# A change to a kernel

A Trainium2 kernel in raw Bass. Each change is traced through the code before it is run; then its result is given, and at the end why.

## The inputs

From the reference program:

~~~python
kernel_name = 'mk_hybrid_d1_jaxref_r8_4687b9'
~~~

The reference program's inputs, by name, type and shape:

~~~text
L0_attn_a_inputs: float32 [2, 1024, 512]
L0_attn_a_conv_w: float32 [3, 512, 384]
L0_attn_a_conv_b: float32 [384]
L0_attn_a_wq: float32 [128, 16, 64]
L0_attn_a_bq: float32 [16, 64]
L0_attn_a_wk: float32 [128, 16, 64]
L0_attn_a_bk: float32 [16, 64]
L0_attn_a_wv: float32 [128, 16, 64]
L0_attn_a_bv: float32 [16, 64]
L0_attn_a_wo: float32 [16, 64, 128]
L0_attn_a_bo: float32 [128]
L0_attn_a_proj_w: float32 [128, 512]
L0_attn_a_proj_b: float32 [512]
L0_attn_b_weight_qkv: float32 [6144, 512]
L0_attn_b_weight_proj: float32 [512, 4096]
L0_ffn_gate_w: float32 [16, 512]
L0_ffn_u: float32 [896, 512]
L0_ffn_g: float32 [896, 512]
L0_ffn_d: float32 [512, 896]
~~~

## The kernel

This version passes the check below. Parts that the changes do not touch are left out, as marked.

~~~python
from contextlib import ExitStack
import concourse.bass as bass
from concourse import mybir
F32 = mybir.dt.float32
F32R = mybir.dt.float32r
BF16 = mybir.dt.bfloat16
ACT = mybir.ActivationFunctionType
ALU = mybir.AluOpType
AX_X = mybir.AxisListType.X
P = 128
SEQS, LEN, DM = 2, 1024, 512
TOK = SEQS * LEN
TILES = TOK // P
KT = DM // P
GROUP = 512
GT = GROUP // P
GROUPS = TOK // GROUP
ST = LEN // P
EPS = 1e-5
TAPS, W, HA, EA = 3, 128, 16, 64
PADDED = LEN + TAPS - 1
HEAD_TILES = HA * EA // P
HPS = 4
# ... lines 24 to 27 left out
HB, KVB, EB = 32, 8, 128
QPG = HB // KVB
ROWS_G = (QPG + 2) * EB
SCALE_B = EB ** -0.5
PIECES_B = 2 + 2 * QPG
RING_B = PIECES_B // 2
EXPERTS, INTER = 16, 56
FF = EXPERTS * INTER
FT = FF // P
# ... lines 37 to 39 left out
def product3(pe, out, w_hi, w_lo, x_hi, x_lo, first, last):
    pe.matmul(out, w_hi, x_hi, start=first, stop=False)
    pe.matmul(out, w_hi, x_lo, start=False, stop=False)
    return pe.matmul(out, w_lo, x_hi, start=False, stop=last)
# ... lines 44 to 46 left out
def pool_copy(pool, out, src, zero):
    return pool.tensor_tensor(out, src, zero, ALU.add)
def take_hi(act, hi, src):
    return act.activation(hi, src, ACT.Copy)
def take_lo(eng, lo, src, hi):
    return eng.tensor_tensor(lo, src, hi.bitcast(F32), ALU.subtract)
def conv_stage(nc, psum, sem, x_sb, ident, qkvT, prefetch, entry, dram):
    with ExitStack() as ctx:
        def buf(name, shape, dt=F32):
            return ctx.enter_context(nc.sbuf_tensor("c_" + name, shape, dt))
# ... lines 57 to 61 left out
        warm = buf("warm", [P, 1])
        w_hi = buf("w_hi", [P, TAPS * KT, 3 * W], F32R)
        w_lo = buf("w_lo", [P, TAPS * KT, 3 * W], F32R)
        conv_b = buf("b", [P, 3])
        eps = buf("eps", [P, 1])
# ... lines 67 to 70 left out
        xn = entry.xn
# ... lines 72 to 81 left out
        def at(t):
# ... lines 83 to 104 left out
        def _(pool):
# ... lines 106 to 111 left out
            for t in range(TAPS):
                pool.wait_ge(s["w_hi_ready"], t + 1)
                for k in range(KT) if t == 0 else [slice(0, KT)]:
                    part = slice(k, k + 1) if t == 0 else k
# ... lines 116 to 118 left out
        def _(dve):
# ... lines 120 to 126 left out
            def norm(t):
                if t % GT == 0:
                    g = t // GT
                    cols = slice(t, t + GT)
# ... lines 131 to 140 left out
            def low(t):
                dve.wait_ge(s["hi"], t + 1)
                cols = slice(at(t), at(t) + P)
# ... lines 144 to 155 left out
        def _(act):
# ... lines 157 to 159 left out
            def root(g):
                act.wait_ge(s["var"], GT * g + GT)
                cols = slice(GT * g, GT * g + GT)
# ... lines 163 to 168 left out
            def high_w(t):
                act.wait_ge(w_in[t], 16)
                take_hi(act, w_hi[:, KT * t:KT * (t + 1), :], w_raw[t]).then_inc(s["w_hi_ready"], 1)
# ... lines 172 to 189 left out
        def _(pe):
# ... lines 191 to 201 left out
            for c, (n, half, o) in enumerate(units):
# ... lines 203 to 205 left out
                for tap in range(TAPS):
# ... lines 207 to 213 left out
                    for k in range(KT):
# ... lines 215 to 217 left out
                        kk, cols = tap * KT + k, slice(o * W, (o + 1) * W)
# ... lines 219 to 224 left out
def attention_a_stage(nc, psum, sem, x_sb, ident, qkvT, pre, entry, dram):
    with ExitStack() as ctx:
        def buf(name, shape, dt=F32):
            return ctx.enter_context(nc.sbuf_tensor("a_" + name, shape, dt))
# ... lines 229 to 240 left out
        prob = buf("prob", [P, 4, HPS, P])
# ... lines 242 to 268 left out
        def _(act):
            act.wait_ge(pre["in"], pre["total"])
            def split(i, o):
                src = qkvT[:, o, ds(i * GROUP, GROUP)]
                take_hi(act, s_hi[:, o, :], src).then_inc(s["vhi"] if o == 2 else s["hi"], 1)
# ... lines 274 to 283 left out
            def group(i, last):
                for u in range(STEPS + DRAIN):
                    if u < STEPS:
                        act.wait_ge(s["vo_done"], STEPS * i + u + 1)
                        if u >= 4:
                            act.wait_ge(s["pv_done"], STEPS * i + u - 3)
                        act.activation(vo[:, u % 4, :], vo_ps[u % 2], ACT.Copy).then_inc(s["vo_ready"], 1)
                    if u in proj_at and not last:
                        q_out(i + 1, proj_at[u][0])
                    if TURN <= u < STEPS + TURN:
                        t = u - TURN
                        act.wait_ge(s["probs_turned"], STEPS * i + t + 1)
                        if t >= 2:
                            act.wait_ge(s["pv_done"], STEPS * i + t - 1)
                        act.activation(probT[:, t % 2, :], turn_ps[t % 2], ACT.Copy).then_inc(s["probT_ready"], 1)
                    if u < STEPS:
                        act.wait_ge(s["shift"], STEPS * i + u + 1)
                        if u >= 2:
                            act.wait_ge(s["rsum_ready"], STEPS * i + u - 1)
                        for m in range(HPS):
                            p = prob[:, u % 4, m, :]
                            act.activation(p, p, ACT.Exp, bias=shift[:, u % 2, m:m + 1], scale=SCALE_A,
                                           accum_out=sums[:, u % 2, m:m + 1]).then_inc(s["exp_done"], 1)
                    if u == STEPS - 3 and not last:
                        split(i + 1, 0)
                        split(i + 1, 1)
                    if u == STEPS + 1 and not last:
                        act.wait_ge(s["vo_done"], STEPS * i + STEPS)
                        split(i + 1, 2)
                    if u >= PV and is_block_end(u - PV):
                        b = (u - PV) // BLOCK_STEPS
                        act.wait_ge(s["pv_done"], STEPS * i + u - PV + 1)
                        if b >= 2:
                            act.wait_ge(s["y_done"], GT * i + b - 1)
                        act.activation(oT[:, b % 2, :], out_ps[b % 2][:, 0:P], ACT.Identity,
                                       bias=obias[:, 0:1]).then_inc(s["oT_ready"], 1)
                    if u in proj_at and not last:
                        q_out(i + 1, proj_at[u][2])
                    if u == GT + 2 and last:
                        entry.root(act, 0)
# ... lines 324 to 334 left out
        def _(dve):
# ... lines 336 to 339 left out
            def split(i, o):
                dve.wait_ge(s["vhi"] if o == 2 else s["hi"], i + 1 if o == 2 else 2 * i + o + 1)
                src = qkvT[:, o, ds(i * GROUP, GROUP)]
                take_lo(dve, s_lo[:, o, :], src, s_hi[:, o, :]).then_inc(s["vlo"] if o == 2 else s["lo"], 1)
# ... lines 344 to 348 left out
            def group(i, last):
                for u in range(STEPS + DRAIN + 1):
# ... lines 351 to 384 left out
                    if u > Y and is_block_end(u - Y - 1):
# ... lines 386 to 389 left out
                        xt = x_sb[:, ds(GT * i + b, 1), :]
                        dve.tensor_tensor(xt, xt, out_ps[b % 2].unsqueeze(1), ALU.add).then_inc(s["y_added"], 1)
# ... lines 392 to 415 left out
        def _(pe):
# ... lines 417 to 429 left out
            def project(i, n):
                w, t = n % 2, n // 2
                if n < 2:
                    pe.wait_ge(s["lo"], 2 * i + w + 1)
                elif n >= 4:
                    pe.wait_ge(s["kh"] if w else s["qh"], HEAD_TILES * i + t - 1)
                cols = slice(t * P, (t + 1) * P)
                product3(pe, proj_ps(n), wqk_hi[:, w, cols], wqk_lo[:, w, cols], s_hi[:, w, :], s_lo[:, w, :],
                         True, True).then_inc(s["projected"], 1)
            def group(i, last):
                for u in range(STEPS + DRAIN + 1):
                    if u < STEPS:
                        b, c = u // BLOCK_STEPS, u % BLOCK_STEPS
                        cols = slice(b * P, (b + 1) * P)
# ... lines 444 to 506 left out
        self.x_sb, self.dram = x_sb, dram
        self.raw = buf("f_raw", [P, 2, 3, DM])
        self.eps = buf("f_eps", [P, 1])
        self.cell = buf("f_cell", [P, 2])
# ... lines 511 to 514 left out
        self.xn = buf("f_xn", [P, GT, DM])
# ... lines 516 to 545 left out
def ffn_stage(nc, psum, entry, ident, dram, run, out, wsum, wv_in):
    s, raw, xn, x_sb = entry.s, entry.raw, entry.xn, entry.x_sb
    FIRST, LAST = GROUPS * run, GROUPS * run + GROUPS - 1
    PARTS = 3
# ... lines 550 to 552 left out
    with ExitStack() as ctx:
        def buf(name, shape, dt=F32):
            return ctx.enter_context(nc.sbuf_tensor(f"f{run}_{name}", shape, dt))
        w_hi = buf("w_hi", [P, FT, PARTS, DM], F32R)
        w_lo = buf("w_lo", [P, FT, PARTS, DM], F32R)
# ... lines 558 to 561 left out
        xT_hi = buf("xT_hi", [P, KT, GROUP], F32R)
        xT_lo = buf("xT_lo", [P, KT, GROUP], F32R)
# ... lines 564 to 579 left out
        def _(sp):
# ... lines 581 to 584 left out
            if wsum is not None:
# ... lines 586 to 588 left out
                with sp.Fori(1, KVB) as g:
                    sp.wait_ge(s["wsum"], g)
                    sp.dma_start(wp, dram["wpT"][ds(g, 1), :, :, :].rearrange("a p q n -> (a p) q n")).then_inc(s["wp_in"], 16)
# ... lines 592 to 594 left out
            if out is not None:
                out_tiles = out.rearrange("(t p) n -> p t n", p=P)
                with sp.Fori(FIRST, LAST) as i:
                    sp.wait_ge(s["y_added"], GT * i + GT)
                    group = ds(GT * (i - FIRST), GT)
                    sp.dma_start(out_tiles[:, group, :], x_sb[:, group, :]).then_inc(s["out"], 16)
                for t in range(GT):
                    sp.wait_ge(s["y_added"], GT * LAST + t + 1)
                    one = slice(TILES - GT + t, TILES - GT + t + 1)
                    sp.dma_start(out_tiles[:, one, :], x_sb[:, one, :]).then_inc(s["out"], 16)
                sp.wait_ge(s["out"], 16 * (GROUPS - 1 + GT))
        @block.gpsimd
        def _(pool):
            def low_w(j):
                for part in range(PARTS):
                    pool.wait_ge(s["w_hi"], W_BEFORE + PARTS * j + part + 1)
                    take_lo(pool, w_lo[:, j, part, :], raw[:, j % 2, part, :], w_hi[:, j, part, :]).then_inc(s["w_lo"], 1)
            def head_sum(g):
                wp = raw[:, :, :, :].rearrange("p a b n -> p (a b) n")
                pool.wait_ge(s["wp_in"], 16 * g + 16)
                pool.tensor_tensor(wp[:, 0:2, :], wp[:, 0:2, :], wp[:, 2:4, :], ALU.add).then_inc(s["wsum1"], 1)
                pool.wait_ge(s["wsum1"], g + 1)
                pool.tensor_tensor(wsum[:, ds(g, 1), :], wp[:, 0:1, :], wp[:, 1:2, :], ALU.add).then_inc(s["wsum"], 1)
            def group(i, first=False, sums=()):
                for j in range(FT):
                    if first and j + 2 < FT:
                        low_w(j + 2)
                    pool.wait_ge(s["h_hi"], FT * i + j + 1)
                    take_lo(pool, hT_lo[:, j % 3, :], hid[:, j % 2, :], hT_hi[:, j % 3, :]).then_inc(s["h_lo"], 1)
                    if wsum is not None and j in sums:
                        head_sum(3 * (i - 1) + sums.index(j))
# ... lines 626 to 635 left out
        def _(act):
            def high_w(j):
                act.wait_ge(*entry.landed(run, j))
                for part in range(PARTS):
                    take_hi(act, w_hi[:, j, part, :], raw[:, j % 2, part, :]).then_inc(s["w_hi"], 1)
# ... lines 641 to 644 left out
            def route(i):
                act.wait_ge(s["logitsT"], i + 1)
                act.activation(lgT[:, :], m_ps, ACT.Copy).then_inc(s["lgT"], 1)
# ... lines 648 to 654 left out
            def high(i, j):
# ... lines 656 to 658 left out
                take_hi(act, hT_hi[:, j % 3, :], hid[:, j % 2, :]).then_inc(s["h_hi"], 1)
            def main(i, last=False, first=False):
                for j in range(FT + 1):
                    if j < FT:
                        gate(i, j)
                    if j == 1:
                        act.wait_ge(s["wT_turned"], i + 1)
                        act.activation(wT[:, :], m_ps[0:2 * EXPERTS, :], ACT.Copy).then_inc(s["wT"], 1)
# ... lines 667 to 680 left out
            take_hi(act, r_hi[:, :, 0:EXPERTS], r_raw[:, :, :]).then_inc(s["consts"], 1)
# ... lines 682 to 686 left out
            act.activation(spread[:, :], spread_raw, ACT.Copy).then_inc(s["consts"], 1)
# ... lines 688 to 694 left out
        def _(dve):
            def low(i, t):
                dve.wait_ge(s["hi"], GT * i + t + 1)
                cols = slice(t * P, (t + 1) * P)
                take_lo(dve, xT_lo[:, :, cols], turn_ps[t].rearrange("p (k n) -> p k n", k=KT),
                        xT_hi[:, :, cols]).then_inc(s["lo"], 1)
            def gate_up(i, j):
                dve.wait_ge(s["silu"], FT * i + j + 1)
                dve.wait_ge(s["u_done"], FT * i + j + 1)
                dve.tensor_tensor(up[:, j % 2, :], silu[:, j % 2, :], u_ps, ALU.mult).then_inc(s["up"], 1)
            def weigh(i, j):
# ... lines 706 to 709 left out
                dve.tensor_tensor(hid[:, j % 2, :], up[:, j % 2, :], w_ps, ALU.mult).then_inc(s["hid"], 1)
            R_STEPS = 16
            def route(i):
                at = [0]
                def done(ins):
                    at[0] += 1
                    ins.then_inc(s["rstep"], 1)
                    dve.wait_ge(s["rstep"], R_STEPS * i + at[0])
# ... lines 718 to 744 left out
                dve.tensor_tensor(a, a, one1, ALU.mult).then_inc(s["routed2"], 1)
                dve.wait_ge(s["routed2"], 3 * i + 1)
                dve.tensor_tensor(a, a, wide(first), ALU.mult).then_inc(s["routed2"], 1)
# ... lines 748 to 751 left out
            def add(i, by_tile=False):
                if not by_tile:
                    dve.wait_ge(s["d_done"], FT * i + FT + D_BEFORE)
                for t in range(GT):
                    if by_tile:
                        dve.wait_ge(s["d_done"], FT * i + FT + D_BEFORE + t)
                    xt = entry.tile(i - FIRST, t)
                    dve.tensor_tensor(xt, xt, y_ps[t].unsqueeze(1), ALU.add).then_inc(s["y_added"], 1)
# ... lines 760 to 785 left out
            take_lo(dve, r_lo[:, :, 0:EXPERTS], r_raw[:, :, :], r_hi[:, :, 0:EXPERTS]).then_inc(s["consts"], 1)
# ... lines 787 to 795 left out
        def _(pe):
            def turn(i, t, first=False):
                pe.wait_ge(s["xn"], GT * i + t + 1)
# ... lines 799 to 813 left out
            def hidden(out, part, j, name):
                pe.wait_ge(s["w_lo"], W_BEFORE + PARTS * j + part + 1)
                for k in range(KT):
                    cols = slice(k * P, (k + 1) * P)
                    ins = product3(pe, out, w_hi[:, j, part, cols], w_lo[:, j, part, cols], xT_hi[:, k, :], xT_lo[:, k, :],
                                   k == 0, k == KT - 1)
                ins.then_inc(s[name], 1)
            def down(i, j, by_tile=False):
                pe.wait_ge(s["w_lo"], W_BEFORE + PARTS * j + D_PART + 1)
                pe.wait_ge(s["h_lo"], FT * i + j + 1)
                for t in range(GT):
                    cols = slice(t * P, (t + 1) * P)
                    ins = product3(pe, y_ps[t], hT_hi[:, j % 3, cols], hT_lo[:, j % 3, cols],
                                   w_hi[:, j, D_PART, :], w_lo[:, j, D_PART, :], j == 0, j == FT - 1)
                    if by_tile or t == GT - 1:
                        ins.then_inc(s["d_done"], 1)
            def expert_weights(i):
                pe.wait_ge(s["w"], i + 1)
                for t in range(GT):
                    ins = pe.transpose(m_ps[0:2 * EXPERTS, t * P:(t + 1) * P], wsplit[:, t, :], ident[:, :])
# ... lines 834 to 841 left out
            def main(i, first=False, last=False):
# ... lines 843 to 861 left out
                if last:
                    down(i, FT - 2)
                    down(i, FT - 1, True)
                else:
                    for t in range(GT):
                        turn(i + 1, t)
                    down(i, FT - 2)
                    router(i + 1)
                    down(i, FT - 1)
                    turn_logits(i + 1)
            for t in range(GT):
                turn(FIRST, t, True)
            pe.wait_ge(s["consts"], CONSTS + 4)
            router(FIRST)
            main(FIRST, first=True)
            with pe.Fori(FIRST + 1, LAST) as i:
                main(i)
            main(LAST, last=True)
def attention_b_stage(nc, psum, sem, x_sb, ident, wsum, wv_in, entry, dram):
    with ExitStack() as ctx:
# ... lines 882 to 891 stand in the diff
def load_wv(sp, wv, wv_in, dram, g, k):
    sp.dma_start(wv[:, k, :], dram["wv"][:, ds(g, 1), :]).then_inc(wv_in[k], 16)
def direct_part(nc, psum, sem, x_sb, ident, xT, dT, wsum, w_in, raw, piece_in, entry, dram):
    with ExitStack() as ctx:
        def buf(name, shape, dt=F32):
            return ctx.enter_context(nc.sbuf_tensor("m_" + name, shape, dt))
        zero16 = buf("zero16", [P, DM], BF16)
        M_hi = buf("M_hi", [P, KT, DM], F32R)
        M_lo = buf("M_lo", [P, KT, DM], F32R)
        x0T = buf("x0T_hi", [P, KT, LEN], F32R), buf("x0T_lo", [P, KT, LEN], F32R)
        stats = buf("stats", [P, TILES, 6])
# ... lines 903 to 909 stand in the diff
        turn_ps = [psum[:, b, :].rearrange("p (k n) -> p k n", k=KT) for b in range(3)]
        M_ps = [psum[:, 4 + c, :] for c in range(KT)]
        Y_BANKS = 4
        into = (x0T, xT, dT)
        block = ctx.enter_context(nc.Block())
        @block.sync
        def _(sp):
            for p in range(RING_B):
                load_piece_b(sp, raw, piece_in, dram, 0, p)
            with sp.Fori(1, KVB // 2) as j:
                for k in range(2):
                    sp.wait_ge(s["M_done"], 2 * j + k - 1)
                    load_wv(sp, wv, w_in, dram, 2 * j + k, k)
        def of_half(a, half):
            return a[:, :].rearrange("p (place h t) -> p place h t", place=SEQS, h=2)[:, :, half, :]
        def pairs(eng, unit):
            for t in range(4):
                unit(t, t % 2, t < 2)
            with eng.Fori(2, ST // 2) as j:
# ... lines 929 to 931 left out
        def _(pool):
            pool.memset(zero16[:, :], 0.0).then_inc(s["set"], 1)
            def diff(t, k, first):
                pool.wait_ge(s["xn"], 2 * t + 2)
                pool.tensor_tensor(xn[:, k, DX, :], xn[:, k, XN0, :], xn[:, k, XN1, :], ALU.subtract).then_inc(s["dx"], 1)
            pairs(pool, diff)
        @block.scalar
        def _(act):
            def root(half):
                act.wait_ge(s["var"], TILES // 2 * (half + 1))
                act.activation(of_half(std, half), of_half(mv[:, :, 1], half), ACT.Sqrt,
                               bias=entry.eps[:, 0:1]).then_inc(s["std"], 1)
            root(0)
            def high(t, k, first):
                for a in range(3):
                    act.wait_ge(s["turned"], 3 * t + a + 1)
                    take_hi(act, into[a][0][:, :, ds(t * P, P)], turn_ps[a]).then_inc(s["hi"], 1)
                if isinstance(t, int) and t == 2:
# ... lines 950 to 952 left out
            for c in range(KT):
                take_hi(act, M_hi[:, c, :], M_ps[c]).then_inc(s["M_hi"], 1)
        @block.vector
        def _(dve):
            def tiles_of(half, place):
                return [ST * place + ST // 2 * half + t for t in range(ST // 2)]
            def stats_of(half, place):
                for t in tiles_of(half, place):
                    dve.bn_stats(stats[:, t, :], x_sb[:, t, :]).then_inc(s["stats"], 1)
# ... lines 962 to 974 left out
            def norm(t, k, first):
                if not first:
                    dve.wait_ge(s["turned"], 3 * t - 3)
                for a in range(2):
                    at = t + ST * a
                    dve.tensor_scalar(xn[:, k, a, :], x_sb[:, ds(at, 1), :], mv[:, ds(at, 1), 0:1].squeeze(1),
                                      rstd[:, ds(at, 1)], ALU.subtract, ALU.mult).then_inc(s["xn"], 1)
            def low(t):
                for a in range(3):
                    dve.wait_ge(s["hi"], 3 * t + a + 1)
                    cols = ds(t * P, P)
                    take_lo(dve, into[a][1][:, :, cols], turn_ps[a], into[a][0][:, :, cols]).then_inc(s["lo"], 1)
# ... lines 987 to 997 left out
            with dve.Fori(2, ST // 2) as j:
# ... lines 999 to 1002 left out
            low(ST - 1)
            for c in range(KT):
                dve.wait_ge(s["M_hi"], c + 1)
                take_lo(dve, M_lo[:, c, :], M_ps[c], M_hi[:, c, :]).then_inc(s["M_lo"], 1)
            for t in range(TILES):
                dve.wait_ge(s["y_done"], t + 1)
                dve.tensor_tensor(x_sb[:, t, :], x_sb[:, t, :], psum[:, t % Y_BANKS, :], ALU.add).then_inc(s["y_added"], 1)
        @block.tensor
        def _(pe):
            def share(t, k, start=False):
                pe.wait_ge(w_in[k], 8 * t + 16 - 8 * k)
                for c in range(KT):
                    ins = pe.matmul(M_ps[c], wv[:, k, c * P:(c + 1) * P], wsum[:, ds(t, 1), :].squeeze(1),
                                    start=start, stop=False, skip_group_check=True)
                ins.then_inc(s["M_done"], 1)
            def unit(t, k, first):
                if not first:
                    share(t, k)
                for a in range(3):
                    if a == DX:
                        pe.wait_ge(s["dx"], t + 1)
                    else:
                        pe.wait_ge(s["xn"], 2 * t + a + 1)
                    if not (first and k == 0):
                        pe.wait_ge(s["lo"], 3 * t - 2 + a)
                    for c in range(KT):
                        ins = pe.transpose(turn_ps[a][:, c, :], xn[:, k, a, c * P:(c + 1) * P], ident[:, :])
                    ins.then_inc(s["turned"], 1)
            for k in range(2):
                share(k, k, k == 0)
            pairs(pe, unit)
            pe.wait_ge(s["set"], 1)
            for c in range(KT):
                ins = pe.matmul(M_ps[c], zero16[:, 0:P], zero16[:, :], start=False, stop=True, skip_group_check=True)
            ins.then_inc(s["M_made"], 1)
            pe.wait_ge(s["lo"], 3 * ST)
            for t in range(TILES):
                hi, lo = (x0T, xT)[t // ST]
                cols = slice((t % ST) * P, (t % ST + 1) * P)
                if t >= Y_BANKS:
                    pe.wait_ge(s["y_added"], t - Y_BANKS + 1)
                for c in range(KT):
                    if t == 0:
                        pe.wait_ge(s["M_lo"], c + 1)
# ... lines 1047 to 1053 stand in the diff
        def buf(name, shape, dt=F32):
            return ctx.enter_context(nc.sbuf_tensor("h_" + name, shape, dt))
# ... lines 1056 to 1076 stand in the diff
            def load(g, first):
                for p in range(RING if first else 0, PIECES):
                    sp.wait_ge(s["w_lo"], PIECES * g + p - RING + 1)
                    load_piece_b(sp, raw, piece_in, dram, g, p)
# ... lines 1081 to 1265 stand in the diff
        ident = ctx.enter_context(nc.sbuf_tensor("ident", [P, P], F32))
        psum = ctx.enter_context(nc.psum_tensor("psum", [P, 8, 512], F32))
        def sem(name):
            return ctx.enter_context(nc.semaphore(name))
        def lasting(name, shape, dt=F32):
            return ctx.enter_context(nc.sbuf_tensor(name, shape, dt))
        entry = FfnEntry(lasting, sem, x_sb, dram)
        with ExitStack() as first:
            def buf(name, shape, dt=F32):
                return first.enter_context(nc.sbuf_tensor(name, shape, dt))
            qkvT = buf("qkvT", [P, 3, TOK])
            pre = {
                "wqk": buf("p_wqk", [P, 2, HA * EA]), "wvT": buf("p_wvT", [P, HEAD_TILES, W]),
                "wo": buf("p_wo", [P, HEAD_TILES, W]), "bq": buf("p_bq", [P, HEAD_TILES]),
                "bk": buf("p_bk", [P, HEAD_TILES]), "bv": buf("p_bv", [P, HEAD_TILES]), "bo": buf("p_bo", [P, 1]),
                "proj_w": buf("p_proj_w", [P, DM]), "proj_b": buf("p_proj_b", [P, DM]), "mask": buf("p_mask", [P, HPS * P]),
            }
            loads = [(pre[n][:], dram[n]) for n in pre]
            pre["loads"], pre["total"], pre["in"] = loads, 16 * len(loads), sem("p_in")
            conv_stage(nc, psum, sem, x_sb, ident, qkvT, pre, entry, dram)
            attention_a_stage(nc, psum, sem, x_sb, ident, qkvT, pre, entry, dram)
        with nc.sbuf_tensor("wsum", [P, KVB, DM], F32) as wsum:
            wv_in = [sem(f"wv_in{k}") for k in range(2)]
            ffn_stage(nc, psum, entry, ident, dram, 0, None, wsum, wv_in)
            attention_b_stage(nc, psum, sem, x_sb, ident, wsum, wv_in, entry, dram)
        ffn_stage(nc, psum, entry, ident, dram, 1, out, None, None)
def kernel(L0_attn_a_inputs, L0_attn_a_conv_w, L0_attn_a_conv_b, L0_attn_a_wq, L0_attn_a_bq, L0_attn_a_wk, L0_attn_a_bk,
# ... lines 1293 to 1304 left out
    wqkv_g = wqkv.reshape(KVB, ROWS_G // EB, EB, KT, P)
    pieces = wqkv_g.transpose(0, 1, 4, 3, 2).reshape(KVB, ROWS_G // EB, P, KT * EB)
    wprojT = np.asarray(L0_attn_b_weight_proj).T.reshape(KVB, QPG, EB, DM)
    order = [QPG, QPG + 1, *range(QPG)]
# ... lines 1309 to 1312 left out
    arrays = {
        "x": np.asarray(L0_attn_a_inputs).reshape(TOK, DM),
        "conv_w": rows(np.asarray(L0_attn_a_conv_w).reshape(TAPS * DM, 3 * W), TAPS * KT),
# ... lines 1316 to 1322 left out
        "proj_b": np.broadcast_to(np.asarray(L0_attn_a_proj_b)[None, :], (P, DM)),
        "mask": np.tile(np.triu(np.full((P, P), MASKED, np.float32), 1), (1, HPS)),
        "ident": np.eye(P, dtype=np.float32),
# ... lines 1326 to 1334 left out
    dram, sent = {}, {}
    for name, a in arrays.items():
        a = np.ascontiguousarray(a)
        sent["in_" + name] = a
        dram[name] = nc.dram_tensor("in_" + name, a.shape, mybir.dt.from_np(a.dtype), kind="ExternalInput").ap()
# ... lines 1340 to 1343 left out
~~~

## The check

Each version is built for the chip and then run in the instruction-level simulator with its race detector on. The run must end, and the outputs must be finite and agree with the reference within bounds. A version can fail by a data race, a semaphore race, a deadlock, NaN or inf, wrong values, a read of memory that it has not written, or a refusal by the build. The simulator fills memory that was never written with NaN and refuses most reads of bytes that still belong to an earlier tile.

## Change 1, to the kernel above

~~~diff
--- before.py
+++ after.py
@@ -882,10 +882,10 @@
         def pair(name):
             return [ctx.enter_context(nc.sbuf_tensor(f"b_{name}_{part}", [P, KT, LEN], F32R)) for part in ("hi", "lo")]
         xT, dT = pair("xT"), pair("dT")
-        raw = ctx.enter_context(nc.sbuf_tensor("b_raw", [P, RING_B, DM], F32))
+        raw = entry.raw[:, :, :, :].rearrange("p a b n -> p (a b) n")
         piece_in = [sem(f"b_piece_in{k}") for k in range(RING_B)]
         direct_part(nc, psum, sem, x_sb, ident, xT, dT, wsum, wv_in, raw, piece_in, entry, dram)
-        head_part(nc, psum, sem, x_sb, xT, dT, wsum, raw, piece_in, entry, dram)
+        head_part(nc, psum, sem, x_sb, ident, xT, dT, wsum, raw, piece_in, entry, dram)
 def load_piece_b(sp, raw, piece_in, dram, g, p):
     src = dram["wB"][ds(g * PIECES_B + p, 1), :, :].rearrange("a p n -> (a p) n")
     sp.dma_start(raw[:, p % RING_B, :], src).then_inc(piece_in[p % RING_B], 16)
@@ -903,7 +903,8 @@
         mv = buf("mv", [P, TILES, 2])
         std = buf("std", [P, TILES])
         rstd = buf("rstd", [P, TILES])
-        xn, wv = entry.raw, entry.xn
+        xn = buf("xn", [P, 2, 3, DM])
+        wv = entry.xn
         names = "set M_done M_made M_hi M_lo stats var std rstd xn dx turned hi lo y_done y_added"
         s = {n: sem("m_" + n) for n in names.split()}
         XN0, XN1, DX = range(3)
@@ -1047,7 +1048,7 @@
                     ins = product3(pe, psum[:, t % Y_BANKS, :], hi[:, c, cols], lo[:, c, cols], M_hi[:, c, :], M_lo[:, c, :],
                                    c == 0, c == KT - 1)
                 ins.then_inc(s["y_done"], 1)
-def head_part(nc, psum, sem, x_sb, xT, dT, spare, raw, piece_in, entry, dram):
+def head_part(nc, psum, sem, x_sb, ident, xT, dT, spare, raw, piece_in, entry, dram):
     xT_hi, xT_lo = xT
     dT_hi, dT_lo = dT
     with ExitStack() as ctx:
@@ -1056,21 +1057,46 @@
         PIECES, RING = PIECES_B, RING_B
         K_AT, V_AT, Q_AT, O_AT = 0, 1, 2, 2 + QPG
         CHUNKS = LEN // GROUP
-        UNITS = CHUNKS * QPG
-        LAST_BANKS = 6, 7, 0, 1
-        w_hi = buf("w_hi", [P, PIECES, DM], F32R)
-        w_lo = buf("w_lo", [P, PIECES, DM], F32R)
-        ones = buf("ones", [P, P], F32R)
-        dk, dv = spare[:, 0:CHUNKS, :], spare[:, CHUNKS:2 * CHUNKS, :]
-        prod, prob, pv = (spare[:, 2 * CHUNKS + n, :] for n in range(3))
-        ones_f, cell = spare[:, 2 * CHUNKS + 3, 0:P], spare[:, 2 * CHUNKS + 3, P:P + 2]
-        warm = spare[:, 2 * CHUNKS + 3, P + 2:P + 3]
-        prod_hi = buf("prod_hi", [P, 2, GROUP], F32R)
-        prod_lo = buf("prod_lo", [P, 2, GROUP], F32R)
-        pv_hi = buf("pv_hi", [P, QPG, GROUP], F32R)
-        pv_lo = buf("pv_lo", [P, QPG, GROUP], F32R)
-        names = "set warmed ones w_hi w_lo dk_done dk dv_done dv q_done prod prod_hi prod_lo summed prob pv pv_hi pv_lo y_done y_added"
+        UNITS = ST
+        ONCE = O_AT + 2
+        kv_w = buf("kv_hi", [P, 2, DM], F32R), buf("kv_lo", [P, 2, DM], F32R)
+        q_w = buf("q_hi", [P, 2, QPG, DM], F32R), buf("q_lo", [P, 2, QPG, DM], F32R)
+        o_w = buf("o_hi", [P, 2, ONCE - O_AT, DM], F32R), buf("o_lo", [P, 2, ONCE - O_AT, DM], F32R)
+        once_w = buf("once_hi", [P, PIECES - ONCE, DM], F32R), buf("once_lo", [P, PIECES - ONCE, DM], F32R)
+        small = buf("small", [P, 4 * QPG + 1])
+        dk = spare[:, 0:CHUNKS, :].rearrange("p c (t e) -> p c t e", t=GT)
+        prod = spare[:, 2:4, :].rearrange("p b (h e) -> p b h e", h=QPG)
+        dv_hi = buf("dv_hi", [P, CHUNKS, GROUP], F32R)
+        dv_lo = buf("dv_lo", [P, CHUNKS, GROUP], F32R)
+        dkT = spare[:, 4, :]
+        diff = small[:, 0:2 * QPG].rearrange("p (b h) -> p b h", b=2)
+        prob = small[:, 2 * QPG:4 * QPG].rearrange("p (b h) -> p b h", b=2)
+        warm = small[:, 4 * QPG:4 * QPG + 1]
+        names = ("warmed w_hi w_lo dk_done dkT dk_turned dk dv_done dv_hi dv_lo q_done prod diff prob o_done o_added")
         s = {n: sem("h_" + n) for n in names.split()}
+        k_ps, v_ps = psum[:, 0, :], psum[:, 1, :]
+        def part(a, slot, p):
+            if p < Q_AT:
+                return kv_w[a][:, p, :]
+            if p < O_AT:
+                return q_w[a][:, slot, p - Q_AT, :]
+            if p < ONCE:
+                return o_w[a][:, slot, p - O_AT, :]
+            return once_w[a][:, p - ONCE, :]
+        def groups(eng, group):
+            group(0, 0)
+            group(1, 1)
+            with eng.Fori(1, KVB // 2 - 1) as j:
+                group(2 * j, 0)
+                group(2 * j + 1, 1)
+            group(KVB - 2, 0)
+            group(KVB - 1, 1)
+        def is_first(g):
+            return isinstance(g, int) and g == 0
+        def is_last(g):
+            return isinstance(g, int) and g == KVB - 1
+        def early(n, least):
+            return isinstance(n, int) and n < least
         block = ctx.enter_context(nc.Block())
         @block.sync
         def _(sp):
@@ -1081,185 +1107,187 @@
             load(0, True)
             with sp.Fori(1, KVB) as g:
                 load(g, False)
+            sp.wait_ge(s["w_lo"], PIECES * KVB)
             for j in range(2):
                 entry.load_piece(sp, 1, j)
         @block.gpsimd
         def _(pool):
-            pool.memset(ones_f[:, :], 1.0).then_inc(s["set"], 1)
-            pool.memset(cell[:, :], 0.0).then_inc(s["set"], 1)
-            pool.wait_ge(s["set"], 2)
-            def split(g, first):
-                for p in range(1 if first else 0, PIECES):
-                    if first and p == 1:
-                        pool.wait_ge(s["w_lo"], 1)
-                    if not first:
-                        if p == K_AT:
-                            pool.wait_ge(s["dk_done"], CHUNKS * g)
-                        elif p == V_AT:
-                            pool.wait_ge(s["dv_done"], CHUNKS * g)
-                        elif p < O_AT:
-                            pool.wait_ge(s["q_done"], UNITS * g - QPG + (p - Q_AT) + 1)
-                        else:
-                            pool.wait_ge(s["y_done"], UNITS * g)
-                    pool.wait_ge(piece_in[p % RING], 16 * (2 * g + p // RING + 1))
-                    pool_copy(pool, w_hi[:, p, :], raw[:, p % RING, :], cell[:, 0:1].broadcast_to([P, DM])).then_inc(s["w_hi"], 1)
+            def low_w(g, slot):
+                for p in range(PIECES):
                     pool.wait_ge(s["w_hi"], PIECES * g + p + 1)
-                    take_lo(pool, w_lo[:, p, :], raw[:, p % RING, :], w_hi[:, p, :]).then_inc(s["w_lo"], 1)
-            split(0, True)
-            with pool.Fori(1, KVB) as g:
-                split(g, False)
+                    take_lo(pool, part(1, slot, p), raw[:, p % RING, :], part(0, slot, p)).then_inc(s["w_lo"], 1)
+            groups(pool, lambda g, slot: None if is_first(g) else low_w(g, slot))
         @block.scalar
         def _(act):
-            act.wait_ge(piece_in[0], 16)
-            take_hi(act, w_hi[:, 0, :], raw[:, 0, :]).then_inc(s["w_hi"], 1)
-            act.wait_ge(s["set"], 2)
-            act.activation(ones[:, :], ones_f[:, :], ACT.Copy).then_inc(s["ones"], 1)
+            def high_w(g, slot, p):
+                if p == K_AT and not early(g, 1):
+                    act.wait_ge(s["dk_done"], CHUNKS * g)
+                if p == V_AT and not early(g, 1):
+                    act.wait_ge(s["dv_done"], CHUNKS * g)
+                if Q_AT <= p < O_AT and not early(g, 2):
+                    act.wait_ge(s["q_done"], UNITS * (g - 1))
+                if O_AT <= p < ONCE and not early(g, 2):
+                    act.wait_ge(s["o_done"], QPG * UNITS * (g - 1))
+                if ONCE <= p and not early(g, 1):
+                    act.wait_ge(s["o_done"], QPG * UNITS * g)
+                act.wait_ge(piece_in[p % RING], 16 * (2 * g + p // RING + 1))
+                take_hi(act, part(0, slot, p), raw[:, p % RING, :]).then_inc(s["w_hi"], 1)
+            def keys(n):
+                if not early(n, 1):
+                    act.wait_ge(s["dk_turned"], n)
+                act.wait_ge(s["dk_done"], n + 1)
+                act.activation(dkT, k_ps, ACT.Copy).then_inc(s["dkT"], 1)
+            def values(n, c):
+                if not early(n, 2):
+                    act.wait_ge(s["o_done"], QPG * GT * (n - 1))
+                act.wait_ge(s["dv_done"], n + 1)
+                take_hi(act, dv_hi[:, c, :], v_ps).then_inc(s["dv_hi"], 1)
+            def turned_keys(n, c):
+                if not early(n, 2):
+                    act.wait_ge(s["prod"], GT * (n - 1))
+                act.wait_ge(s["dk_turned"], n + 1)
+                act.activation(dk[:, c, :, :], k_ps.rearrange("p (t e) -> p t e", t=GT), ACT.Copy).then_inc(s["dk"], 1)
+            def weight(u, b):
+                if not early(u, 2):
+                    act.wait_ge(s["o_added"], QPG * (u - 1))
+                act.wait_ge(s["diff"], u + 1)
+                act.activation(prob[:, b, :], diff[:, b, :], ACT.Sigmoid, scale=SCALE_B).then_inc(s["prob"], 1)
+            PER_UNIT = 2
+            def group(g, slot):
+                for t in range(UNITS):
+                    u, n, c = UNITS * g + t, CHUNKS * g + t // GT + 1, (t // GT + 1) % CHUNKS
+                    has_next = not (is_last(g) and t >= GT)
+                    if t == 0 and not is_first(g):
+                        for p in range(ONCE, PIECES):
+                            high_w(g, slot, p)
+                    weight(u, t % 2)
+                    if t % GT == 1 and has_next:
+                        keys(n)
+                        values(n, c)
+                    if t % GT == 2 and has_next:
+                        turned_keys(n, c)
+                    at = PER_UNIT * (t - 2)
+                    if 0 <= at < ONCE and not is_last(g):
+                        for p in range(at, at + PER_UNIT):
+                            high_w(g + 1, 1 - slot, p)
+            for p in range(PIECES):
+                high_w(0, 0, p)
+                if p == Q_AT:
+                    keys(0)
+                if p == Q_AT + 2:
+                    values(0, 0)
+            turned_keys(0, 0)
             entry.root(act, GROUPS)
-            act.activation(warm, ones_f[:, 0:1], ACT.Sigmoid).then_inc(s["warmed"], 1)
-            def prob_of(u, k, r):
-                act.wait_ge(s["summed"], u + 1)
-                act.activation(prob[:, :], psum[:, 4 + k, :], ACT.Sigmoid, scale=SCALE_B).then_inc(s["prob"], 1)
-                act.wait_ge(s["pv"], u + 1)
-                take_hi(act, pv_hi[:, r, :], pv[:, :]).then_inc(s["pv_hi"], 1)
-            def prod_of(u, k):
-                act.wait_ge(s["prod"], u + 1)
-                take_hi(act, prod_hi[:, k, :], prod[:, :]).then_inc(s["prod_hi"], 1)
-            def group(g, first):
-                for c in range(CHUNKS):
-                    for r in range(QPG):
-                        u = UNITS * g + QPG * c + r
-                        prev = not (first and c == 0 and r == 0)
-                        if r == 0:
-                            act.wait_ge(s["dk_done"], CHUNKS * g + c + 1)
-                            act.activation(dk[:, c, :], psum[:, 0, :], ACT.Copy).then_inc(s["dk"], 1)
-                            if prev:
-                                prob_of(u - 1, 1, QPG - 1)
-                            act.wait_ge(s["dv_done"], CHUNKS * g + c + 1)
-                            act.activation(dv[:, c, :], psum[:, 1, :], ACT.Copy).then_inc(s["dv"], 1)
-                            prod_of(u, 0)
-                        else:
-                            prod_of(u, r % 2)
-                            prob_of(u - 1, (r - 1) % 2, r - 1)
-            group(0, True)
-            with act.Fori(1, KVB) as g:
-                group(g, False)
-            prob_of(UNITS * KVB - 1, 1, QPG - 1)
+            act.activation(warm, entry.eps[:, 0:1], ACT.Sigmoid).then_inc(s["warmed"], 1)
+            groups(act, group)
         @block.vector
         def _(dve):
-            def pv_of(u, c, k, r, begin=False):
-                if not begin:
-                    dve.wait_ge(s["pv_lo"], u)
+            def low_values(n, c):
+                dve.wait_ge(s["dv_hi"], n + 1)
+                take_lo(dve, dv_lo[:, c, :], v_ps, dv_hi[:, c, :]).then_inc(s["dv_lo"], 1)
+            def differ(u, t):
+                b = t % 2
+                if not early(u, 2):
+                    dve.wait_ge(s["prob"], u - 1)
+                dve.wait_ge(s["q_done"], u + 1)
+                q = psum[:, 2 + b, :].rearrange("p (h e) -> p h e", h=QPG)
+                keys = dk[:, t // GT, t % GT, :].unsqueeze(1).broadcast_to([P, QPG, EB])
+                dve.tensor_tensor(prod[:, b, :, :], q, keys, ALU.mult).then_inc(s["prod"], 1)
+                dve.wait_ge(s["prod"], u + 1)
+                dve.tensor_reduce(diff[:, b, :], prod[:, b, :, :], AX_X, ALU.add).then_inc(s["diff"], 1)
+            def add(u, t):
                 dve.wait_ge(s["prob"], u + 1)
-                dve.tensor_tensor(pv[:, :], prob[:, :], dv[:, c, :], ALU.mult).then_inc(s["pv"], 1)
-                dve.wait_ge(s["pv_hi"], u + 1)
-                take_lo(dve, pv_lo[:, r, :], pv[:, :], pv_hi[:, r, :]).then_inc(s["pv_lo"], 1)
-            def prod_of(u, c, k, begin=False):
-                if not begin:
-                    dve.wait_ge(s["prod_lo"], u)
-                dve.wait_ge(s["q_done"], u + 1)
-                dve.tensor_tensor(prod[:, :], psum[:, 2 + k, :], dk[:, c, :], ALU.mult).then_inc(s["prod"], 1)
-                dve.wait_ge(s["prod_hi"], u + 1)
-                take_lo(dve, prod_lo[:, k, :], prod[:, :], prod_hi[:, k, :]).then_inc(s["prod_lo"], 1)
-            def add(chunk, c, banks=(6, 7, 6, 7)):
-                for t in range(GT):
-                    dve.wait_ge(s["y_done"], GT * chunk + t + 1)
-                    xt = x_sb[:, ST + GT * c + t, :]
-                    dve.tensor_tensor(xt, xt, psum[:, banks[t], :], ALU.add).then_inc(s["y_added"], 1)
-            def group(g, first):
-                for c in range(CHUNKS):
-                    for r in range(QPG):
-                        u = UNITS * g + QPG * c + r
-                        prev = not (first and c == 0)
-                        if r == 0:
-                            if prev:
-                                pv_of(u - 1, 1 - c, 1, QPG - 1)
-                            dve.wait_ge(s["dk"], CHUNKS * g + c + 1)
-                            prod_of(u, c, 0, not prev)
-                        else:
-                            prod_of(u, c, r % 2)
-                            if r == 1 and prev:
-                                add(CHUNKS * g + c - 1, 1 - c)
-                            if r == 1:
-                                dve.wait_ge(s["dv"], CHUNKS * g + c + 1)
-                            pv_of(u - 1, c, (r - 1) % 2, r - 1, not prev and r == 1)
-            dve.wait_ge(s["w_hi"], 1)
-            take_lo(dve, w_lo[:, 0, :], raw[:, 0, :], w_hi[:, 0, :]).then_inc(s["w_lo"], 1)
+                xt = x_sb[:, ST + t, :]
+                for r in range(QPG):
+                    if not early(u, 1) or r:
+                        dve.wait_ge(s["o_added"], QPG * u + r)
+                    dve.wait_ge(s["o_done"], QPG * u + r + 1)
+                    dve.scalar_tensor_tensor(xt, psum[:, 4 + r, :], prob[:, t % 2, r:r + 1], xt,
+                                             ALU.mult, ALU.add).then_inc(s["o_added"], 1)
+            def group(g, slot):
+                for t in range(UNITS):
+                    u, n, c = UNITS * g + t, CHUNKS * g + t // GT + 1, (t // GT + 1) % CHUNKS
+                    if t % GT == 0:
+                        dve.wait_ge(s["dk"], n)
+                    differ(u, t)
+                    if not (is_first(g) and t == 0):
+                        add(u - 1, (t - 1) % UNITS)
+                    if t % GT == 1 and not (is_last(g) and t >= GT):
+                        low_values(n, c)
+            for p in range(PIECES):
+                dve.wait_ge(s["w_hi"], p + 1)
+                take_lo(dve, part(1, 0, p), raw[:, p % RING, :], part(0, 0, p)).then_inc(s["w_lo"], 1)
+                if p == Q_AT + 2:
+                    low_values(0, 0)
             for t in range(GT):
                 entry.stat(dve, 0, t)
             entry.moments(dve, GROUPS)
             entry.reciprocal(dve, GROUPS)
             for t in range(GT):
                 entry.norm(dve, 0, t)
-            group(0, True)
-            with dve.Fori(1, KVB) as g:
-                group(g, False)
-            pv_of(UNITS * KVB - 1, CHUNKS - 1, 1, QPG - 1)
-            add(CHUNKS * KVB - 1, CHUNKS - 1, LAST_BANKS)
+            groups(dve, group)
+            add(UNITS * KVB - 1, UNITS - 1)
         @block.tensor
         def _(pe):
-            def product(g, p, out, m_hi, m_lo, c, name):
+            def product(g, n, c, p, out, name):
                 pe.wait_ge(s["w_lo"], PIECES * g + p + 1)
                 cols = slice(c * GROUP, (c + 1) * GROUP)
                 for k in range(KT):
                     w = slice(k * P, (k + 1) * P)
-                    ins = product3(pe, out, w_hi[:, p, w], w_lo[:, p, w], m_hi[:, k, cols], m_lo[:, k, cols], k == 0, k == KT - 1)
+                    ins = product3(pe, out, kv_w[0][:, p, w], kv_w[1][:, p, w], dT_hi[:, k, cols], dT_lo[:, k, cols],
+                                   k == 0, k == KT - 1)
                 ins.then_inc(s[name], 1)
-            def score(u, k, may_wait=True):
-                pe.wait_ge(s["ones"], 1)
-                pe.wait_ge(s["prod_lo"], u + 1)
-                if may_wait:
-                    pe.wait_ge(s["prob"], u - 1)
-                pe.matmul(psum[:, 4 + k, :], ones[:, :], prod_hi[:, k, :], start=True, stop=False)
-                pe.matmul(psum[:, 4 + k, :], ones[:, :], prod_lo[:, k, :], start=False, stop=True).then_inc(s["summed"], 1)
-            def project(chunk, first):
-                pe.wait_ge(s["pv_lo"], QPG * chunk + QPG)
+            def keys_values(g, n, c):
+                if not early(n, 1):
+                    pe.wait_ge(s["dk"], n)
+                product(g, n, c, K_AT, k_ps, "dk_done")
+                if not early(n, 1):
+                    pe.wait_ge(s["dv_lo"], n)
+                product(g, n, c, V_AT, v_ps, "dv_done")
+            def turn_keys(n):
+                pe.wait_ge(s["dkT"], n + 1)
                 for t in range(GT):
-                    if not (first and t < 2):
-                        pe.wait_ge(s["y_added"], GT * chunk + t - 1)
-                    cols = slice(t * P, (t + 1) * P)
-                    for r in range(QPG):
-                        ins = product3(pe, psum[:, 6 + t % 2, :], pv_hi[:, r, cols], pv_lo[:, r, cols],
-                                       w_hi[:, O_AT + r, :], w_lo[:, O_AT + r, :], r == 0, r == QPG - 1)
-                    ins.then_inc(s["y_done"], 1)
-            def group(g, first):
-                for c in range(CHUNKS):
-                    for r in range(QPG):
-                        u = UNITS * g + QPG * c + r
-                        begin = first and c == 0
-                        if r == 0:
-                            if not begin:
-                                pe.wait_ge(s["dk"], CHUNKS * g + c)
-                            product(g, K_AT, psum[:, 0, :], dT_hi, dT_lo, c, "dk_done")
-                            if not begin:
-                                score(u - 1, 1)
-                                pe.wait_ge(s["dv"], CHUNKS * g + c)
-                            product(g, V_AT, psum[:, 1, :], dT_hi, dT_lo, c, "dv_done")
-                        if not (begin and r < 2):
-                            pe.wait_ge(s["prod"], u - 1)
-                        product(g, Q_AT + r, psum[:, 2 + r % 2, :], xT_hi, xT_lo, c, "q_done")
-                        if r == 1 and not begin:
-                            if c == 1:
-                                pe.wait_ge(s["w_lo"], PIECES * g + PIECES)
-                            project(CHUNKS * g + c - 1, first and c == 1)
-                        if r:
-                            score(u - 1, (r - 1) % 2, not (begin and r < 3))
-            group(0, True)
-            with pe.Fori(1, KVB) as g:
-                group(g, False)
-            last = CHUNKS * KVB - 1
-            pe.wait_ge(s["y_added"], GT * last)
-            pe.wait_ge(s["dk"], last + 1)
-            pe.wait_ge(s["dv"], last + 1)
-            for r in range(QPG):
-                if r == 2:
-                    score(UNITS * KVB - 1, 1)
-                pe.wait_ge(s["pv_lo"], QPG * last + r + 1)
-                for t, bank in enumerate(LAST_BANKS):
-                    cols = slice(t * P, (t + 1) * P)
-                    ins = product3(pe, psum[:, bank, :], pv_hi[:, r, cols], pv_lo[:, r, cols],
-                                   w_hi[:, O_AT + r, :], w_lo[:, O_AT + r, :], r == 0, r == QPG - 1)
-                    if r == QPG - 1:
-                        ins.then_inc(s["y_done"], 1)
+                    ins = pe.transpose(k_ps[:, t * P:(t + 1) * P], dkT[:, t * P:(t + 1) * P], ident[:, :])
+                ins.then_inc(s["dk_turned"], 1)
+            def queries(g, u, t, slot):
+                pe.wait_ge(s["w_lo"], PIECES * g + O_AT)
+                if not early(u, 2):
+                    pe.wait_ge(s["prod"], u - 1)
+                out = psum[:, 2 + t % 2, :].rearrange("p (h e) -> p h e", h=QPG)
+                cols = slice(t * P, (t + 1) * P)
+                for k in range(KT):
+                    w = slice(k * P, (k + 1) * P)
+                    ins = product3(pe, out, xT_hi[:, k, cols], xT_lo[:, k, cols], q_w[0][:, slot, :, w], q_w[1][:, slot, :, w],
+                                   k == 0, k == KT - 1)
+                ins.then_inc(s["q_done"], 1)
+            def project(g, u, t, slot):
+                if t % GT == 0:
+                    pe.wait_ge(s["dv_lo"], CHUNKS * g + t // GT + 1)
+                c, cols = t // GT, slice(t % GT * P, (t % GT + 1) * P)
+                for r in range(QPG):
+                    if t == 0:
+                        pe.wait_ge(s["w_lo"], PIECES * g + O_AT + r + 1)
+                    if not early(u, 1):
+                        pe.wait_ge(s["o_added"], QPG * (u - 1) + r + 1)
+                    product3(pe, psum[:, 4 + r, :], dv_hi[:, c, cols], dv_lo[:, c, cols],
+                             part(0, slot, O_AT + r), part(1, slot, O_AT + r), True, True).then_inc(s["o_done"], 1)
+            def group(g, slot):
+                for t in range(UNITS):
+                    u, n, c = UNITS * g + t, CHUNKS * g + t // GT + 1, (t // GT + 1) % CHUNKS
+                    has_next = not (is_last(g) and t >= GT)
+                    queries(g, u, t, slot)
+                    if t:
+                        project(g, u - 1, t - 1, slot)
+                    elif not is_first(g):
+                        project(g - 1, u - 1, UNITS - 1, 1 - slot)
+                    if t % GT == 1 and has_next:
+                        keys_values(g + (t // GT), n, c)
+                    if t % GT == 2 and has_next:
+                        turn_keys(n)
+            keys_values(0, 0, 0)
+            turn_keys(0)
+            groups(pe, group)
+            project(KVB - 1, UNITS * KVB - 1, UNITS - 1, 1)
 def layer(nc, dram, out):
     with ExitStack() as ctx:
         x_sb = ctx.enter_context(nc.sbuf_tensor("x_sb", [P, TILES, DM], F32))
~~~

### Trace

1. The hunks in order.
 - `attention_b_stage`: `raw` becomes a view of `entry.raw` (6 slots of 512 floats); `b_raw` disappears; `ident` is passed on.
 - `direct_part`: `xn` becomes its own `[P, 2, 3, DM]` buffer; `wv` stays on `entry.xn`.
 - `head_part` buffers: `kv_w`, `q_w` and `o_w` (two slots each for q and o), `once_w`, `small`, `dv_hi/lo`; `dk`, `prod`, `dkT` lie in `spare` tiles 0-1, 2-3, 4. There are new semaphores, and `groups` drives groups 0 to 7.
 - Sync: one added wait `w_lo >= PIECES * KVB`.
 - Pool: low parts only, for groups 1 to 7. ACT: all high parts, `keys`, `values`, `turned_keys`, `weight`.
 - DVE: low parts of group 0, `differ`, `add`, `low_values`. PE: banks 0/1 for keys and values, 2/3 for queries, 4-7 for projections.

2. Space in `head_part`. Constants: QPG=4, PIECES=10, RING=5, O_AT=6, ONCE=8, UNITS=8. The printed outer buffers are x_sb 32768, ident 512, entry.raw 12288, entry.xn 8192, wsum 16384, and the xT and dT pairs 65536, which is 135680. Old head: 40960 + 512 + 8192 + 16384 + b_raw 10240 = 76288, total 211968. New head: kv 8192, q 32768, o 16384, once 8192, small 68, dv 8192 = 73796, total 209476. That is below the total that already fits, with the same unseen small buffers. `direct_part` grows by 12288 - 10240 = 2048 to 198784, far from the roughly 208 KiB of the Trainium skill's SBUF page. Space closes.

3. `raw` over `entry.raw`. Run 0 of the FFN reads `raw` within its own block, which ends before `direct_part` loads five pieces. `direct_part` no longer writes its normalised data to `entry.raw`, since `xn` is separate. New `xn`: DVE writes parts 0 and 1, Pool writes DX after `s["xn"]`, PE reads after those counts; reuse is held by `turned >= 3 * t - 3`, which includes unit t-2's DX. At the end, does `entry.load_piece(sp, 1, j)` overwrite unread pieces? `sp.wait_ge(s["w_lo"], PIECES * KVB)` asks for 80: DVE gives 10, Pool 70. Each low part follows its high part, so all reads of `raw` are done.

4. `w_lo` has two producers. Can Pool's first increment mix with DVE's ten? Pool waits `w_hi >= 11`, made by ACT in group 0 at t=2, after `weight(2)`, which waits `diff >= 3`. DVE issues that third reduce after `add(0)`, whose last wait is `o_done >= 4`; PE reaches that only past `w_lo >= 10`. So every DVE increment is observed before Pool starts. The SP waits 1 to 10 are met by DVE alone. This closes by a chain of waits rather than by queue order.

5. Prelude. ACT does high parts 0..2, `keys(0)` (`dk_done >= 1`), parts 3, 4, `values(0,0)`, parts 5..9, `turned_keys`. PE needs `w_lo` 1 and 2 for keys and values, both from DVE. DVE after piece 4 waits `dv_hi >= 1`, which needs only `dv_done`. Piece 9's load waits `w_lo >= 5`, already given. `turn_keys(0)` waits `dkT >= 1`. No cycle. DVE then runs stat, moments, reciprocal against ACT's `root`, which follows `turned_keys`; PE supplies that without DVE.

6. High-part sequence. `at = 2 * (t - 2)` gives pieces 0-1, 2-3, 4-5, 6-7 at t=2..5; pieces 8, 9 come at t=0 of the next group. The count is therefore `10g+p+1` in order. Each slot's wait `16 * (2 * g + p // RING + 1)` matches one load, and the next load of that slot waits for the piece's `w_lo`, so only one DMA per semaphore is in flight.

7. Overwrite of weights. For group 1 at t=2: K waits `dk_done >= 2`, given by PE at t=1. For group 2 (first reuse of slot 0): q waits `q_done >= 8`, o waits `o_done >= 32`, both group 0's totals; the last projection of group 0 runs at group 1, t=0. Once pieces of group 1 wait `o_done >= 32`. Could ACT's wait at t=0 block that projection? PE's `queries(8)` needs `w_lo >= 16` (pieces 0..5) and `prod >= 7`; `project(unit 7)` needs `o_added >= 28`, from `add(6)` at t=7 using prob 7. None needs ACT's t=0 step. It closes.

8. Banks 0 and 1 in a middle trip, group 1, t=5: n=4, c=0, and PE calls `keys_values(2, 4, 0)`. It waits `dk >= 4` (bank 0 read by ACT), then `w_lo >= 21`, supplied from ACT's t=2, and later `dv_lo >= 4` (bank 1 read by ACT and DVE, DVE after `dv_hi`). `keys` waits `dk_turned >= 4` before rewriting `dkT`; `turn_keys` waits `dkT >= 5` before writing bank 0. `turned_keys` waits `prod >= 12` before replacing `dk[0]`, used by units 8..11. `values` waits `o_done >= 48`; units 0..11 give 48 by PE's t=4. The Trainium skill's PSUM page requires engines to be kept apart by bank and quadrant; these waits do so.

9. Units. Bank 2+t%2 is rewritten after `prod >= u - 1`; `diff[b]` after `prob >= u - 1`; `prob[b]` after `o_added >= 4(u-1)`; bank 4+r after that bank's `o_added`. DVE waits for `prod` before the reduce and for each `o_added` before the next in-place add, so the VectorE page's warning on unsynchronised same-engine reads is met. At u=63 the final `add(63, 7)` follows PE's trailing `project(7, 63, 7, 1)`; slot 1 is right for group 7. Steps t=4..7 of group 7 start no next keys.

10. Loop order at t=1, where DVE waits for ACT, ACT for PE: PE runs `queries(1)`, `project(0)`, `keys_values`; it needs neither DVE's `low_values` of this step nor ACT's. ACT then does `keys` and `values`, DVE follows. At t=2 PE waits `dkT`, which ACT gave at t=1. No cycle. `Fori(1, 3)` covers groups 2..5, with 6 and 7 unrolled.

11. Values and operands. Keys come out as [e, token], and the transpose gives [token, e]. Queries are [token, head, e]; the product summed over e gives the same score. The sum over r of `prob` times (`dv` @ O_r) equals projecting `prob * dv`, since `prob` is one number per token and head. `tensor_tensor` and `scalar_tensor_tensor` each have one PSUM input, and Pool touches SBUF only. Transpose operands are all F32. `warm` reads `entry.eps`, already used as a bias by `direct_part`, so the removed memsets leave no reader. `dkT`, `dk`, `prod`, `diff` and `prob` are all written before their first reads.

12. No fault survived. The riskiest access is the reuse of `entry.raw`, both by the next FFN's preload, closed by `sp.wait_ge(s["w_lo"], PIECES * KVB)`, and by the two-producer `w_lo`, closed by `o_done >= 4`. What remains open is unseen entry code and builder limits. The forecast is a pass.

Verdict before the run: it passes the check (chance of passing: 86 in 100).

### Result

The version passed the check.

## Why change 1 passed

A near version was refused by the build:

~~~text
AssertionError: ran out of SBUF while allocating tensor h_o_lo (dt.float32r[128, 2, 4, 512]); need 16384B, have 8992B (base=220352, top=229344)
  line 1306, in layer: attention_b_stage(nc, psum, sem, x_sb, ident, wsum, wv_in, entry, dram)
  line 888, in attention_b_stage: head_part(nc, psum, sem, x_sb, ident, xT, dT, wsum, raw, piece_in, entry, dram)
  line 1062, in head_part: o_w = buf("o_hi", [P, 2, QPG, DM], F32R), buf("o_lo", [P, 2, QPG, DM], F32R)
  line 1055, in buf: return ctx.enter_context(nc.sbuf_tensor("h_" + name, shape, dt))
~~~

From that version to this one (the hunks that bear on the fault; 4 others are left out):

~~~diff
--- before.py
+++ after.py
@@ -883,5 +883,5 @@
             return [ctx.enter_context(nc.sbuf_tensor(f"b_{name}_{part}", [P, KT, LEN], F32R)) for part in ("hi", "lo")]
         xT, dT = pair("xT"), pair("dT")
-        raw = ctx.enter_context(nc.sbuf_tensor("b_raw", [P, RING_B, DM], F32))
+        raw = entry.raw[:, :, :, :].rearrange("p a b n -> p (a b) n")
         piece_in = [sem(f"b_piece_in{k}") for k in range(RING_B)]
         direct_part(nc, psum, sem, x_sb, ident, xT, dT, wsum, wv_in, raw, piece_in, entry, dram)
@@ -904,5 +904,6 @@
         std = buf("std", [P, TILES])
         rstd = buf("rstd", [P, TILES])
-        xn, wv = entry.raw, entry.xn
+        xn = buf("xn", [P, 2, 3, DM])
+        wv = entry.xn
         names = "set M_done M_made M_hi M_lo stats var std rstd xn dx turned hi lo y_done y_added"
         s = {n: sem("m_" + n) for n in names.split()}
@@ -1058,13 +1059,15 @@
         CHUNKS = LEN // GROUP
         UNITS = ST
+        ONCE = O_AT + 2
         kv_w = buf("kv_hi", [P, 2, DM], F32R), buf("kv_lo", [P, 2, DM], F32R)
         q_w = buf("q_hi", [P, 2, QPG, DM], F32R), buf("q_lo", [P, 2, QPG, DM], F32R)
-        o_w = buf("o_hi", [P, 2, QPG, DM], F32R), buf("o_lo", [P, 2, QPG, DM], F32R)
+        o_w = buf("o_hi", [P, 2, ONCE - O_AT, DM], F32R), buf("o_lo", [P, 2, ONCE - O_AT, DM], F32R)
+        once_w = buf("once_hi", [P, PIECES - ONCE, DM], F32R), buf("once_lo", [P, PIECES - ONCE, DM], F32R)
+        small = buf("small", [P, 4 * QPG + 1])
+        dk = spare[:, 0:CHUNKS, :].rearrange("p c (t e) -> p c t e", t=GT)
+        prod = spare[:, 2:4, :].rearrange("p b (h e) -> p b h e", h=QPG)
         dv_hi = buf("dv_hi", [P, CHUNKS, GROUP], F32R)
         dv_lo = buf("dv_lo", [P, CHUNKS, GROUP], F32R)
-        dkT = spare[:, 0, :]
-        dk = spare[:, 1:1 + CHUNKS, :].rearrange("p c (t e) -> p c t e", t=GT)
-        prod = spare[:, 3:5, :].rearrange("p b (h e) -> p b h e", h=QPG)
-        small = spare[:, 5, :]
+        dkT = spare[:, 4, :]
         diff = small[:, 0:2 * QPG].rearrange("p (b h) -> p b h", b=2)
         prob = small[:, 2 * QPG:4 * QPG].rearrange("p (b h) -> p b h", b=2)
@@ -1103,4 +1108,5 @@
             with sp.Fori(1, KVB) as g:
                 load(g, False)
+            sp.wait_ge(s["w_lo"], PIECES * KVB)
             for j in range(2):
                 entry.load_piece(sp, 1, j)
@@ -1121,6 +1127,8 @@
                 if Q_AT <= p < O_AT and not early(g, 2):
                     act.wait_ge(s["q_done"], UNITS * (g - 1))
-                if O_AT <= p and not early(g, 2):
+                if O_AT <= p < ONCE and not early(g, 2):
                     act.wait_ge(s["o_done"], QPG * UNITS * (g - 1))
+                if ONCE <= p and not early(g, 1):
+                    act.wait_ge(s["o_done"], QPG * UNITS * g)
                 act.wait_ge(piece_in[p % RING], 16 * (2 * g + p // RING + 1))
                 take_hi(act, part(0, slot, p), raw[:, p % RING, :]).then_inc(s["w_hi"], 1)
~~~

Space is where this design could most easily break. The rule comes from the message: the next tensor must fit between `base` and `top=229344`.

The near version stopped at `h_o_lo`: 220352 + 16384 = 236736, 7392 too many. Its printed buffers up to there are 135680, `b_raw` 10240, `kv` 8192, `q` 32768 and `o_hi` 16384, together 203264. The other 17088 of the base is outside this list (the printed `f_eps` and `f_cell` are only 12 bytes of it); most of it is likely the 16 KiB scratch that the Trainium skill's SBUF page sets aside.

Two edits fit it. `raw = entry.raw[...]` drops 10240. `ONCE = O_AT + 2` double-buffers only two output pieces: `o_w` falls from 32768 to 16384 and `once_w` adds 8192. With `small` the printed total is 209476; plus 17088 it is 226564, leaving about 2,780. Either saving alone would overflow: 236804 without the alias, 234756 without `ONCE` (not run).

The savings need guards. `xn = buf("xn", [P, 2, 3, DM])` moves normalised data off the memory now holding pieces. `sp.wait_ge(s["w_lo"], PIECES * KVB)` keeps the next FFN's loads off unread pieces. `act.wait_ge(s["o_done"], QPG * UNITS * g)` protects the single-copy pieces.

The trace in hindsight. The forecast was right. Step 2 decided the point on which the near version failed: its head total 73796 and overall 209476 recount exactly, 2492 below the earlier fitting 211968. The message supports that comparison: adding the other 17088 gives 226564 against 229344. Steps 3 and 7 close the hazards that the savings create: 10 + 70 = 80 low parts before the preload, and `o_done >= 32` before group 1's single-copy pieces are written. Step 4's two producers of `w_lo` are ordered through `o_done >= 4`. No step's conclusion is false; step 2's list of printed buffers omits `f_eps` and `f_cell` (12 bytes), and step 8 calls group 1 a middle trip although `groups` unrolls it before the `Fori`. Step 12 left unseen entry code and builder limits open; the pass settles both for this check, not for a chip. Steps 2 and 3 partly rested on left-out buffers and entry code.

To carry over. When weights are double-buffered near the SBUF limit, add up every live buffer against a total known to fit. For each buffer aliased or kept single to save space, find the wait that holds its next writer behind its last reader.
